# A change to a kernel

A Trainium2 kernel in raw Bass for eight cores. Each change is traced through the code before it is run; then its result is given, and at the end why.

## The inputs

From the reference program:

~~~python
kernel_name = 'mk_seq_postln_d1_jaxref_1024_264e7f'
def setup_inputs(seed: int = 0):
    np.random.seed(seed)
    _w = jnp.asarray
    def _L0_attn_setup():
        import jax, jax.numpy as jnp
        import numpy as np
        B, S, D, H = (2, 2048, 1024, 16)
        DK = D // H
        THETA = 10000.0
        def _rope_tables(seq_len, d_k, theta):
            pos = jnp.arange(seq_len, dtype=jnp.float32)
            dim = jnp.arange(0, d_k, 2, dtype=jnp.float32)
            inv_freq = 1.0 / theta ** (dim / d_k)
            angle = pos[:, None] * inv_freq[None, :]
            angle = jnp.repeat(angle, 2, axis=-1)
            return (jnp.cos(angle), jnp.sin(angle))
        def _apply_rope(x, cos, sin):
            x1 = x[..., ::2]
            x2 = x[..., 1::2]
            x_perm = jnp.stack([-x2, x1], axis=-1).reshape(x.shape)
            return x * cos + x_perm * sin
        key = jax.random.key(seed)
        ks = jax.random.split(key, 5)
        std = np.sqrt(2.0 / (D + D)).astype(np.float32)
        return {'x': jax.random.normal(ks[0], (B, S, D), dtype=jnp.float32), 'Wq': jax.random.normal(ks[1], (D, D), dtype=jnp.float32) * std, 'Wk': jax.random.normal(ks[2], (D, D), dtype=jnp.float32) * std, 'Wv': jax.random.normal(ks[3], (D, D), dtype=jnp.float32) * std, 'Wo': jax.random.normal(ks[4], (D, D), dtype=jnp.float32) * std}
    _L0_attn_in = _L0_attn_setup()
    def _L0_ffn_setup():
        import jax, jax.numpy as jnp
        import numpy as np
        def _binarize(w):
            alpha = jax.lax.stop_gradient(jnp.mean(jnp.abs(w), axis=1, keepdims=True))
            bw = alpha * jnp.sign(w)
            return w + jax.lax.stop_gradient(bw - w)
        key = jax.random.key(seed)
        k1, k2, k3, k4, k5 = jax.random.split(key, 5)
        D, H = (1024, 4096)
        x = jax.random.normal(k1, (64, 196, D), dtype=jnp.float32)
        w1 = jax.random.normal(k2, (H, D), dtype=jnp.float32) * 0.02
        b1 = jax.random.normal(k3, (H,), dtype=jnp.float32) * 0.02
        w2 = jax.random.normal(k4, (D, H), dtype=jnp.float32) * 0.02
        b2 = jax.random.normal(k5, (D,), dtype=jnp.float32) * 0.02
        return {'x': x, 'w1': w1, 'b1': b1, 'w2': w2, 'b2': b2}
    _L0_ffn_in = _L0_ffn_setup()
    _d = {
        "L0_attn_x": _L0_attn_in["x"],
        "L0_attn_Wq": _L0_attn_in["Wq"],
        "L0_attn_Wk": _L0_attn_in["Wk"],
        "L0_attn_Wv": _L0_attn_in["Wv"],
        "L0_attn_Wo": _L0_attn_in["Wo"],
        "L0_ffn_w1": _L0_ffn_in["w1"],
        "L0_ffn_b1": _L0_ffn_in["b1"],
        "L0_ffn_w2": _L0_ffn_in["w2"],
        "L0_ffn_b2": _L0_ffn_in["b2"],
    }
    _x0 = _d["L0_attn_x"]
    _d["L0_attn_x"] = jax.random.normal(jax.random.fold_in(jax.random.key(seed), 1), (16, 2048, 1024), dtype=_x0.dtype)
    del _x0
    return _d
~~~

## The kernel

This version passes the check below. Parts that the changes do not touch are left out, as marked.

~~~python
import contextlib
import math
import numpy as np
import ml_dtypes
import concourse.bass as bass
import concourse.mybir as mybir
F32 = mybir.dt.float32
BF16 = mybir.dt.bfloat16
AF = mybir.ActivationFunctionType
ALU = mybir.AluOpType
AX = mybir.AxisListType
LN_EPS = 1e-5
NEG_BIG = -1.0e30
NSEQ, S, D, H, DK, FF = 2, 2048, 1024, 16, 64, 4096
THETA = 10000.0
NPAIR, NT, NDC, NFC, NBLK = 8, 16, 8, 32, 4
SCALE = 1.0 / math.sqrt(DK)
NPT = 4
STEPS = [(P, Ts, k) for P in range(NSEQ * NPAIR) for Ts in range(NBLK) for k in range(4 * Ts + 4)]
NST = len(STEPS)
PER = NST // (NSEQ * NPAIR)
def first_step(P, Ts):
    return P * PER + 2 * Ts * (Ts + 1)
def last_step(P, Ts):
    return first_step(P, Ts) + 4 * Ts + 3
def unit_mms(u):
    return {"N": 2, "B": 1, "T": 4, "Z": 1}.get(u[0], 8)
def fill_units():
    out = []
    for P in range(NSEQ * NPAIR):
        for b in range(NBLK):
            due, rel = first_step(P, b) - 9, (P - 1) * PER
            if P == 7:
                due = 6 * PER + 7 + 6 * b
            if P == 0:
# ... lines 36 to 38 left out
    for s in range(NSEQ):
        for h in range(2):
            for t in range(NT):
                P = 8 * s + 4 * h
# ... lines 43 to 47 left out
                if (s, h) == (1, 1):
                    due, rel = min(due, 10 * PER + 20 + 3 * t), 8 * PER + 32
                if s == 0 and h == 0 and t < 4:
                    due = -1
                out.append((due, rel, ("V", s, h, t)))
    for q in range(4):
        out.append((76 + 64 * q, 72 + 64 * q, ("A", q)))
    for n in range(NSEQ * NT):
        s, t = n // NT, n % NT
        at = 8 * PER + 16 + 16 * t if s == 0 else last_step(15, t // 4) + 10
        due = at + 8 if s == 0 else 700 + 4 * t
        out += [(due, at, ("W", s, t, 0)), (due + 8 - 7 * s, at, ("W", s, t, 1)),
                (due + 20 - 17 * s, at, ("T", s, t, 0)), (due + 22 - 18 * s, at, ("T", s, t, 1))]
    return sorted(out, key=lambda x: x[0])
def make_plan():
    plan, later, seq = [], [], [0]
    ended, forced = {}, set()
    order = fill_units()
    def at(tick, what):
        seq[0] += 1
        later.append((tick, seq[0], what))
        later.sort(key=lambda x: x[:2])
    def flush(tick):
        while later and later[0][0] <= tick:
            plan.append(later.pop(0)[2])
    def done(u, tick):
        kind = u[0]
        ended[u] = tick
        if kind in "QK":
            plan.append(("qk_evict", u))
            plan.append(("swap", u))
            at(tick + 5, ("rope", u))
            if kind == "K" and u[2] == 3 and u[1] + 2 < NSEQ * NPAIR:
                at(tick + 1, ("wqk_load", u[1] + 2))
            if kind == "K" and u[1] == 7:
# ... lines 83 to 87 left out
            plan.append(("n_reduce", u))
        elif kind == "B":
            plan.append(("n_bound", u))
        elif kind == "V":
            plan.append(("v_evict", u))
            if u[3] == NT - 1 and u[1:3] != (1, 1):
                at(tick + 2, ("wv_load", u[1] + u[2], 1 - u[2]))
        elif kind == "A":
            plan.append(("a_evict", u))
            if u[1] < 3:
                i = 8 * u[1] + 8
                at(max(tick + 1, 16 + 8 * i), ("w1_prep", i))
                at(max(tick + 5, 20 + 8 * i), ("w1_store", i))
        elif kind == "W":
            plan.append(("w_add", u))
            if u[3] == 1:
                n = u[1] * NT + u[2]
                at(tick + 1, ("ln_mean", u))
                at(tick + 3, ("ln_norm", u))
                if n + 2 < NSEQ * NT:
                    at(tick + 6, ("xres_load", n + 2))
                if u[1:3] == (0, 15):
                    at(max(tick + 1, last_step(15, 0) + 8), ("aw_load", 1, 0))
                    at(max(tick + 1, last_step(15, 1) + 8), ("aw_load", 1, 1))
                if u[1:3] in ((1, 3), (1, 7)):
                    Ts = 2 + u[2] // 4
                    at(max(tick + 1, last_step(15, Ts) + 8), ("aw_load", 1, Ts))
                if u[1:3] == (1, 15):
                    for q in range(4, 8):
                        at(tick + 1, ("bw2_load", q))
        elif kind == "T":
            plan.append(("t_evict", u))
            if u[3] == 1:
                at(tick + 2, ("t_store", u))
        elif kind == "Z":
            plan.append(("z_evict", u))
            if u[1] == 1:
                at(tick + 1, ("bw1_load", 2))
    def ready(due, rel, u, n):
# ... lines 127 to 137 left out
        if u[0] == "W" and m >= 2:
            return ("T", (m - 2) // NT, (m - 2) % NT, 1) in ended
        if u[0] == "T":
            return ended.get(("W", u[1], u[2], 1), n) <= n - 7
        return True
    def whole(u, tick):
        order[:] = [x for x in order if x[2] != u]
        for i in range(unit_mms(u)):
            plan.append(("fill", u, i))
        done(u, tick)
    plan.append(("x_load", 0, 0))
    plan.append(("wqk_load", 0))
    plan.append(("wv_load", 0, 0))
    for b in range(1, NBLK):
        plan.append(("x_load", 0, b))
    plan.append(("wqk_load", 1))
    for u in (("Q", 0, 0), ("K", 0, 0)):
        whole(u, 0)
    for t in range(2):
        whole(("V", 0, 0, t), 0)
    whole(("N", 0, 0), 0)
    whole(("V", 0, 0, 2), 0)
    flush(6)
    whole(("V", 0, 0, 3), 0)
    whole(("B", 0, 0), 0)
    for i in range(NFC):
        at(12 + 8 * i, ("w1_load", i))
        if i % 8 or i == 0:
            at(16 + 8 * i, ("w1_prep", i))
            at(20 + 8 * i, ("w1_store", i))
        n = 12 * PER + 4 + 19 * i // 4
        at(n, ("w2_load", i))
        at(n + 6, ("w2_prep", i))
        at(n + 10, ("w2_store", i))
    at(8 * PER + 2, ("wo_load",))
    for Ts in range(NBLK):
# ... lines 174 to 179 left out
    def emit_fill(n, count):
        nonlocal open_unit, i_mm
        made = 0
        while made < count:
            if open_unit is None:
                held = False
                for x in order:
                    if ready(*x, n) and not (held and x[2][0] in "QKV"):
                        open_unit, i_mm = x[2], 0
                        order.remove(x)
                        break
                    held = held or x[2][0] in "QKV"
                if open_unit is None:
                    break
            plan.append(("fill", open_unit, i_mm))
            i_mm += 1
            made += 1
            if i_mm == unit_mms(open_unit):
                done(open_unit, n)
                open_unit = None
        return made
    held_pv = None
    for n in range(NST + 2):
        flush(n)
        if n < NST:
            P, Ts, k = STEPS[n]
            if k == 0:
# ... lines 207 to 210 left out
                        if u not in ended:
                            forced.add(u)
                            whole(u, n)
                want = [("rope", ("Q", P, Ts)), ("rope", ("K", P, Ts))]
                while any(w in [x[2] for x in later] for w in want):
                    plan.append(later.pop(0)[2])
            plan.append(("score", n))
        rest = unit_mms(open_unit) - i_mm if open_unit else 0
        rate, total = 3.0 if n >= 600 else 0.0, rest
        for due, rel, u in order:
# ... lines 221 to 224 left out
        want = credit
# ... lines 226 to 229 left out
        if n >= 2:
# ... lines 231 to 237 left out
                plan.append(("pv", n - 2))
            if n - 2 == last_step(P, Ts):
                plan.append(("group", P, Ts))
                at(n + 4, ("group_out", P, Ts))
    if open_unit:
        emit_fill(NST + 2, unit_mms(open_unit) - i_mm)
    tick = NST + 4
# ... lines 245 to 250 left out
    for u in range(8):
        for fc in range(NFC):
            plan.append(("f1", u, fc))
            if u == 0:
                tick += 2
                flush(tick)
                emit_fill(tick, 12)
        while u == 0 and (order or open_unit):
            tick += 2
            flush(tick)
            emit_fill(tick, 12)
        flush(10 ** 9)
# ... lines 263 to 276 left out
SEM_NAMES = (
    "c_cos0", "c_sin0", "c_cos1", "c_sin1", "c_small", "c_b2", "v_one", "v_ones",
    "x_ld0", "x_ld1", "x_ld2", "x_ld3", "wqk_ld0", "wqk_ld1", "wv_ld", "wo_ld",
    "fill_done", "fill_free0", "fill_free1", "score", "prob", "pv",
    "raw_ev", "swap0", "swap1", "swap2", "swap3", "square", "rope_cos", "rope_sin", "rope",
    "n_max", "n_rhs", "n_bc", "n_kk", "n_prod", "n_sq", "n_root", "bound", "v_ev",
    "num_ev", "den_ln", "den_inv", "att", "att_st0", "att_st1",
    "w1_ld0", "w1_ld1", "w1_ld2", "w1_sign", "w1_acc", "w1_neg", "w1_st0", "w1_st1", "a1_ev",
# ... lines 285 to 292 left out
def build_program():
    nc = bass.Bass("TRN2", target_bir_lowering=False)
    def ext(name, shape, dt=F32):
        return nc.dram_tensor(name, shape, dt, kind="ExternalInput").ap()
    def scratch(name, shape, dt):
        return nc.dram_tensor(name, shape, dt, kind="Internal").ap()
# ... lines 299 to 308 left out
    cosd = ext("cosd", [128, S], BF16)
    sind = ext("sind", [128, S], BF16)
# ... lines 311 to 314 left out
    y = nc.dram_tensor("y", [NSEQ, S, D], F32, kind="ExternalOutput").ap()
# ... lines 316 to 318 left out
    x2_d = scratch("x2_d", [NSEQ * NT, 128, D], F32)
    x2t_d = scratch("x2t_d", [NSEQ * NT, 128, D], BF16)
    AR = nc.alloc_sbuf_tensor("AR", [128, 105472], BF16).ap()
    def area(at, size, dt=BF16):
        a = AR[:, at // 2:(at + size) // 2]
        return a if dt == BF16 else a.bitcast(dt)
# ... lines 325 to 327 left out
    vbuf = [area(49152 + 24576 * h, 24576) for h in range(2)]
    q_fm = [area(98304 + 8192 * i, 4096) for i in range(2)]
    k_fm = [area(98304 + 8192 * i + 4096, 4096) for i in range(2)]
    raw = [area(114688 + 1024 * i, 1024) for i in range(4)]
    swp = [area(118784 + 1024 * i, 1024) for i in range(4)]
    rt = [area(122880 + 1024 * i, 1024) for i in range(2)]
    sqb = [area(124928 + 1024 * i, 1024) for i in range(2)] + [
        area(206848 + 1024 * i, 1024) for i in range(2)]
    pt = [area(126976 + 2048 * i, 2048) for i in range(NPT)]
# ... lines 337 to 341 left out
    xres = [area(169984 + 4096 * i, 4096, F32) for i in range(2)]
    ybuf = [area(178176 + 4096 * i, 4096, F32) for i in range(2)]
# ... lines 344 to 348 left out
    cosb = area(194560, 4096)
    sinb = area(198656, 4096)
    b2s = area(202752, 4096, F32)
# ... lines 352 to 361 left out
    def small(name, shape, dt):
        return nc.alloc_sbuf_tensor(name, shape, dt).ap()
# ... lines 364 to 380 left out
    psS = nc.alloc_psum_tensor("psS", [128, 2048], F32).ap()
    psP = nc.alloc_psum_tensor("psP", [128, 1024], F32).ap()
    psF = nc.alloc_psum_tensor("psF", [128, 1024], F32).ap()
    def v_tile(h, t):
        return vbuf[h][:, t * 768:(t + 1) * 768]
    plan = make_plan()
    units, qk_no, v_no, n_no, b_no = {}, {}, {}, {}, {}
    for ev in plan:
# ... lines 389 to 408 left out
    n_fill = len(units)
    def bank(u):
        i = units[u] % 2
        return psF[:, i * 512:(i + 1) * 512]
    stack = contextlib.ExitStack()
    SEM = {name: stack.enter_context(nc.semaphore(name)) for name in SEM_NAMES}
    def sync_prog(e):
        for dst, src in ((ident, identd), (sel, seld), (sel4, sel4d), (maskt, masktd), (b1s, b1r)):
            e.dma_start(out=dst, in_=src).then_inc(SEM["c_small"], 16)
        for i, c in enumerate((slice(0, 512), slice(512, S))):
            e.dma_start(out=cosb[:, c], in_=cosd[:, c]).then_inc(SEM["c_cos%d" % i], 16)
            e.dma_start(out=sinb[:, c], in_=sind[:, c]).then_inc(SEM["c_sin%d" % i], 16)
        for ev in plan:
            what = ev[0]
            if what == "swap":
                i = qk_no[ev[1]]
                if i == 8:
                    e.dma_start(out=b2s, in_=b2b).then_inc(SEM["c_b2"], 16)
                e.wait_ge(SEM["raw_ev"], i + 1)
                if i >= 4:
                    e.wait_ge(SEM["rope_sin"], i - 3)
                for to, frm in ((0, 32), (32, 0), (64, 96), (96, 64)):
                    e.dma_start(out=swp[i % 4][to:to + 32, :], in_=raw[i % 4][frm:frm + 32, :]
                                ).then_inc(SEM["swap%d" % (i % 4)], 16)
            elif what == "group_out":
                g = ev[1] * NBLK + ev[2]
                P, Ts = ev[1], ev[2]
                e.wait_ge(SEM["att"], g + 1)
# ... lines 437 to 450 left out
            elif what == "aw_load":
# ... lines 452 to 456 left out
                if s == 1 and i == 1 and Ts == 1:
                    e.wait_ge(SEM["pv"], last_step(11, 3) + 1)
                before = (s, Ts - 1 - s) if Ts - 1 - s >= 0 else (0, 3) if s == 1 and i == 0 else None
                if before:
# ... lines 461 to 464 left out
            elif what == "xres_load":
                n = ev[1]
                if n >= 2:
                    e.wait_ge(SEM["res_add"], 2 * n - 2)
                    e.wait_ge(SEM["x2_st%d" % (n % 2)], 16 * (n // 2))
                else:
                    e.wait_ge(SEM["w1_st0"], 16 * 16)
                    e.wait_ge(SEM["w1_st1"], 16 * 16)
                    e.wait_ge(SEM["a1_ev"], 4)
                e.dma_start(out=xres[n % 2], in_=xs[n // NT, (n % NT) * 128:(n % NT + 1) * 128, :]
                            ).then_inc(SEM["xres_ld%d" % (n % 2)], 16)
            elif what == "ln_norm":
                n = ev[1][1] * NT + ev[1][2]
                e.wait_ge(SEM["x2_b2"], n + 1)
                e.dma_start(out=x2_d[n], in_=xres[n % 2]).then_inc(SEM["x2_st%d" % (n % 2)], 16)
            elif what == "t_store":
                n = ev[1][1] * NT + ev[1][2]
                e.wait_ge(SEM["t_ev"], 2 * n + 2)
                e.dma_start(out=x2t_d[n], in_=x2t[n % 2]).then_inc(SEM["t_st%d" % (n % 2)], 16)
            elif what == "bw1_load":
                q = ev[1]
                if q < 2:
                    e.wait_ge(SEM["w1_st0"], 16 * 16)
                    e.wait_ge(SEM["w1_st1"], 16 * 16)
                    e.wait_ge(SEM["fill_done"], max(last_use[(1, 2 * q)], last_use[(1, 2 * q + 1)]))
                elif q == 2:
                    e.wait_ge(SEM["fill_done"], units[("Z", 1)] + 1)
# ... lines 492 to 507 left out
            elif what == "x2f_load":
# ... lines 509 to 511 left out
                if u == 0:
                    e.wait_ge(SEM["rope"], 2 * NSEQ * NPAIR * NBLK)
                elif u == 1:
                    e.wait_ge(SEM["t_st0"], 16 * NT)
# ... lines 516 to 521 left out
            elif what == "w2_load":
                i = ev[1]
                if i == 0:
                    e.wait_ge(SEM["pv"], last_step(11, 3) + 1)
                if i >= 3:
                    e.wait_ge(SEM["w2_sign"], i - 2)
# ... lines 528 to 533 left out
            elif what == "xr_load":
                n = 4 * ev[1] + ev[2]
                e.wait_ge(SEM["x2_st%d" % (n % 2)], 16 * (n // 2 + 1))
                if n < 2:
                    e.wait_ge(SEM["x2_st0"], 16 * NT)
                    e.wait_ge(SEM["x2_st1"], 16 * NT)
                else:
                    e.wait_ge(SEM["f_add"], n - 1)
                e.dma_start(out=xres[n % 2], in_=x2_d[n]).then_inc(SEM["xr_ld%d" % (n % 2)], 16)
            elif what == "f_out":
                n = 4 * ev[1] + ev[2]
                e.wait_ge(SEM["f_x"], n + 1)
                e.dma_start(out=y[n // NT, (n % NT) * 128:(n % NT + 1) * 128, :],
                            in_=ybuf[n % 2]).then_inc(SEM["y_st%d" % (n % 2)], 16)
        e.wait_ge(SEM["y_st0"], 16 * NT)
        e.wait_ge(SEM["y_st1"], 16 * NT)
    def pool_prog(e):
# ... lines 551 to 557 left out
        for ev in plan:
# ... lines 559 to 564 left out
            elif what == "wqk_load":
                P = ev[1]
# ... lines 567 to 577 left out
            elif what == "swap":
                u = ev[1]
                i = qk_no[u]
                e.wait_ge(SEM["raw_ev"], i + 1)
                if i >= 4:
                    e.wait_ge(SEM["fill_done"], units[("N",) + qk_units[i - 4][1:]] + 1)
                e.tensor_tensor(sqb[i % 4], raw[i % 4], raw[i % 4], ALU.mult).then_inc(
                    SEM["square"], 1)
            elif what == "rope":
                i = qk_no[ev[1]]
                b = ev[1][2]
                if ev[1][1] == 0 and b < 2:
                    e.wait_ge(SEM["c_sin%d" % b], 16)
                e.wait_ge(SEM["swap%d" % (i % 4)], 64 * (i // 4 + 1))
                if i >= 1:
                    e.wait_ge(SEM["rope"], i)
                e.tensor_tensor(rt[1], swp[i % 4], sinb[:, b * 512:(b + 1) * 512],
                                ALU.mult).then_inc(SEM["rope_sin"], 1)
            elif what == "n_bound":
                i = b_no[ev[1]]
                P, b = ev[1][1], ev[1][2]
                e.wait_ge(SEM["n_sq"], i + 1)
                if i > 0:
                    e.wait_ge(SEM["bound"], i)
                e.tensor_tensor(nroot, nsq, half, ALU.pow).then_inc(SEM["n_root"], 1)
                e.wait_ge(SEM["n_root"], i + 1)
                if P >= 2:
                    e.wait_ge(SEM["prob"], last_step(P - 2, b) + 1)
                c = (P % 2) * 4 + b
                e.tensor_scalar(bia[:, c:c + 1], nroot, -SCALE, None, ALU.mult).then_inc(
                    SEM["bound"], 1)
            elif what == "group_out":
# ... lines 610 to 612 left out
                if g >= 2:
                    e.wait_ge(SEM["att_st%d" % (g % 2)], 16 * (g // 2))
                e.tensor_tensor(aob[g % 2], numb[g % 2], denb[g % 2], ALU.mult).then_inc(
                    SEM["att"], 1)
            elif what == "ln_mean":
                n = ev[1][1] * NT + ev[1][2]
                o = 2 * (n % 2)
                e.wait_ge(SEM["ln_mv"], n + 1)
                e.tensor_scalar(rstd[:, o:o + 1], mv[:, o + 1:o + 2], LN_EPS, None,
                                ALU.add).then_inc(SEM["ln_eps"], 1)
                e.wait_ge(SEM["ln_eps"], n + 1)
                e.tensor_tensor(rstd[:, o + 1:o + 2], rstd[:, o:o + 1], mhalf, ALU.pow).then_inc(
                    SEM["ln_rstd"], 1)
            elif what == "w2_prep":
                i = ev[1]
                if i > 0:
                    e.wait_ge(SEM["w2_abs"], i + 1)
                    if i > 1:
                        e.wait_ge(SEM["w2_acc"], i - 1)
                    e.tensor_tensor(w2acc, w2acc, w2abs, ALU.add).then_inc(SEM["w2_acc"], 1)
            elif what == "ln_norm":
                n = ev[1][1] * NT + ev[1][2]
                e.wait_ge(SEM["ln_x"], n + 1)
                if n >= 2:
                    e.wait_ge(SEM["fill_done"], units[("T", (n - 2) // NT, (n - 2) % NT, 1)] + 1)
                e.tensor_copy(x2bf[n % 2], ybuf[n % 2]).then_inc(SEM["x2_bf"], 1)
                if n == 0:
                    e.wait_ge(SEM["c_b2"], 16)
                e.tensor_tensor(xres[n % 2], ybuf[n % 2], b2s, ALU.add).then_inc(SEM["x2_b2"], 1)
            elif what == "f_out":
                n = 4 * ev[1] + ev[2]
                o = 2 * (n % 2)
                e.wait_ge(SEM["f_mv"], n + 1)
                e.tensor_scalar(rstd[:, o:o + 1], mv[:, o + 1:o + 2], LN_EPS, None,
                                ALU.add).then_inc(SEM["f_eps"], 1)
                e.wait_ge(SEM["f_eps"], n + 1)
                e.tensor_tensor(rstd[:, o + 1:o + 2], rstd[:, o:o + 1], mhalf, ALU.pow).then_inc(
                    SEM["f_rstd"], 1)
    def pe_prog(e):
# ... lines 652 to 654 left out
        for ev in plan:
            what = ev[0]
            if what == "fill":
# ... lines 658 to 678 left out
                elif kind == "N":
                    j = qk_no[("QK"[i],) + u[1:]]
                    e.wait_ge(SEM["square"], j + 1)
                    mm = e.matmul(ps[32 * i:32 * i + 32, :], sel, sqb[j % 4], start=True, stop=True)
                elif kind == "B":
# ... lines 684 to 794 left out
    def act_prog(e):
        e.wait_ge(SEM["v_one"], 5)
        for ev in plan:
# ... lines 798 to 812 left out
            elif what == "group":
                g = ev[1] * NBLK + ev[2]
                e.wait_ge(SEM["pv"], last_step(ev[1], ev[2]) + 1)
                if g >= 2:
                    e.wait_ge(SEM["att"], g - 1)
# ... lines 818 to 824 left out
            elif what == "t_evict" and ev[1][1] == 1:
# ... lines 826 to 828 left out
                if hf == 0:
                    e.wait_ge(SEM["t_st%d" % (t % 2)], 16 * ((NT + t) // 2))
                e.copy(x2t[t % 2][:, hf * 512:(hf + 1) * 512], bank(u)).then_inc(
                    SEM["fill_free%d" % (units[u] % 2)], 1)
                e.wait_ge(SEM["fill_free%d" % (units[u] % 2)], units[u] // 2 + 1)
# ... lines 834 to 846 left out
            elif what == "f1":
# ... lines 848 to 854 left out
                elif n == 8:
                    e.wait_ge(SEM["rope"], 2 * NSEQ * NPAIR * NBLK)
                elif n == 20:
                    e.wait_ge(SEM["pv"], NST)
                    e.wait_ge(SEM["att"], NSEQ * NPAIR * NBLK)
                e.activation(h_fm[fc], psS[:, (fc % 4) * 512:(fc % 4 + 1) * 512], AF.Gelu,
                             bias=b1s[:, fc:fc + 1], scale=a1[:, fc:fc + 1]).then_inc(
                    SEM["gelu"], 1)
    def dve_prog(e):
# ... lines 864 to 867 left out
        def free(u):
            return SEM["fill_free%d" % (units[u] % 2)]
        for ev in plan:
            what = ev[0]
            if what == "qk_evict":
                u = ev[1]
                i = qk_no[u]
                e.wait_ge(SEM["fill_done"], units[u] + 1)
                if i >= 4:
                    e.wait_ge(SEM["rope"], i - 3)
                    e.wait_ge(SEM["square"], i - 3)
                e.tensor_copy(raw[i % 4], bank(u)).then_inc(SEM["raw_ev"], 1)
                e.wait_ge(SEM["raw_ev"], i + 1)
                e.sem_inc(free(u), 1)
            elif what == "rope":
                w, P, b = ev[1]
                i = qk_no[ev[1]]
                if i >= 1:
                    e.wait_ge(SEM["rope"], i)
                if P == 0 and b < 2:
                    e.wait_ge(SEM["c_cos%d" % b], 16)
                e.tensor_tensor(rt[0], raw[i % 4], cosb[:, b * 512:(b + 1) * 512],
                                ALU.mult).then_inc(SEM["rope_cos"], 1)
                e.wait_ge(SEM["rope_sin"], i + 1)
                e.wait_ge(SEM["rope_cos"], i + 1)
                if P >= 2:
                    e.wait_ge(SEM["score"], last_step(P - 2, 3) + 1)
                dst = (q_fm if w == "Q" else k_fm)[P % 2]
                e.tensor_tensor(dst[:, b * 512:(b + 1) * 512], rt[0], rt[1], ALU.add).then_inc(
                    SEM["rope"], 1)
            elif what == "n_reduce":
                u = ev[1]
                i = n_no[u]
                e.wait_ge(SEM["fill_done"], units[u] + 1)
                if i >= 1:
                    e.wait_ge(SEM["n_rhs"], i)
                e.reduce_max(nmax, bank(u)[0:64, :], axis=AX.X).then_inc(SEM["n_max"], 1)
                e.wait_ge(SEM["n_max"], i + 1)
                e.sem_inc(free(u), 1)
                if i >= 2:
                    e.wait_ge(SEM["n_bc"], i - 1)
                e.tensor_scalar(nrhs[i % 2], sel4, nmax, None, ALU.mult).then_inc(
                    SEM["n_rhs"], 1)
            elif what == "n_bound":
# ... lines 912 to 916 left out
                if i > 0:
                    e.wait_ge(SEM["n_root"], i)
                if b == 0:
                    e.tensor_copy(kk[P % 2][:, 0:2], ps[:, 2:4]).then_inc(SEM["n_kk"], 1)
                else:
                    e.tensor_tensor(kk[P % 2][:, 2 * b:2 * b + 2], ps[:, 2:4],
                                    kk[P % 2][:, 2 * b - 2:2 * b], ALU.max).then_inc(SEM["n_kk"], 1)
                e.wait_ge(SEM["n_kk"], i + 1)
                e.tensor_tensor(prod, ps[:, 0:2], kk[P % 2][:, 2 * b:2 * b + 2],
                                ALU.mult).then_inc(free(u), 1)
                e.wait_ge(free(u), units[u] // 2 + 1)
                e.tensor_tensor(nsq, prod[:, 0:1], prod[:, 1:2], ALU.max).then_inc(SEM["n_sq"], 1)
                e.wait_ge(SEM["n_sq"], i + 1)
            elif what == "v_evict":
# ... lines 931 to 935 left out
                if s == 1:
                    e.wait_ge(SEM["pv"], last_step(4 * h + 3, 3) + 1)
                dst = v_tile(h, t).rearrange("p (r c i) -> p r c i", c=3, i=64)[:, :, 0::2, :]
                e.tensor_copy(dst, bank(u).rearrange("p (r c i) -> p r c i", c=2, i=64)).then_inc(
                    SEM["v_ev"], 1)
                e.wait_ge(SEM["v_ev"], v_no[u] + 1)
                e.sem_inc(free(u), 1)
            elif what == "group":
                g = ev[1] * NBLK + ev[2]
                e.wait_ge(SEM["pv"], last_step(ev[1], ev[2]) + 1)
                if g >= 2:
                    e.wait_ge(SEM["att"], g - 1)
# ... lines 948 to 951 left out
            elif what == "w1_prep":
                i = ev[1]
                e.wait_ge(SEM["w1_ld%d" % (i % 3)], 16 * (i // 3 + 1))
                if i % 8 == 0:
                    if i:
                        e.wait_ge(SEM["a1_ev"], i // 8)
                    e.scalar_tensor_tensor(w1acc, w1f[i % 3], -1.0, w1f[i % 3], ALU.mult,
                                           ALU.max).then_inc(SEM["w1_acc"], 1)
                else:
                    e.wait_ge(SEM["w1_acc"], i)
# ... lines 962 to 973 left out
            elif what == "w_add":
# ... lines 975 to 978 left out
                if hf == 0:
                    e.wait_ge(SEM["xres_ld%d" % (n % 2)], 16 * (n // 2 + 1))
                    if n >= 2:
                        e.wait_ge(SEM["x2_b2"], n - 1)
                c = slice(hf * 512, (hf + 1) * 512)
                e.tensor_tensor(ybuf[n % 2][:, c], bank(u), xres[n % 2][:, c], ALU.add).then_inc(
                    SEM["res_add"], 1)
                e.wait_ge(SEM["res_add"], 2 * n + hf + 1)
                e.sem_inc(free(u), 1)
                o = 12 * (n % 2) + 6 * hf
                e.bn_stats(bst[:, o:o + 6], ybuf[n % 2][:, c]).then_inc(SEM["ln_st"], 1)
            elif what == "ln_mean":
                n = ev[1][1] * NT + ev[1][2]
# ... lines 992 to 998 left out
            elif what == "ln_norm":
# ... lines 1000 to 1003 left out
                e.tensor_scalar(ybuf[n % 2], ybuf[n % 2], mv[:, o:o + 1], rstd[:, o + 1:o + 2],
                                ALU.subtract, ALU.mult).then_inc(SEM["ln_x"], 1)
            elif what == "t_evict" and ev[1][1] == 0:
                u = ev[1]
                t, hf = u[2], u[3]
                e.wait_ge(SEM["fill_done"], units[u] + 1)
                if hf == 0 and t >= 2:
                    e.wait_ge(SEM["t_st%d" % (t % 2)], 16 * (t // 2))
                e.tensor_copy(x2t[t % 2][:, hf * 512:(hf + 1) * 512], bank(u)).then_inc(
                    SEM["t_ev"], 1)
                e.wait_ge(SEM["t_ev"], 2 * t + hf + 1)
                e.sem_inc(free(u), 1)
            elif what == "w2_prep":
# ... lines 1017 to 1022 left out
                e.scalar_tensor_tensor(w2abs if i else w2acc, w2f[i % 3], -1.0, w2f[i % 3],
                                       ALU.mult, ALU.max).then_inc(SEM["w2_abs"], 1)
            elif what == "z_evict":
                u = ev[1]
# ... lines 1027 to 1031 left out
            elif what == "f_out":
# ... lines 1033 to 1036 left out
                if n >= 2:
                    e.wait_ge(SEM["y_st%d" % (n % 2)], 16 * (n // 2))
                else:
                    e.wait_ge(SEM["x2_bf"], NSEQ * NT)
                    e.wait_ge(SEM["x2_b2"], NSEQ * NT)
                e.tensor_tensor(yb, (psP, psF)[j % 2], alpha2, ALU.mult).then_inc(SEM["f_mul"], 1)
                e.wait_ge(SEM["f_mul"], n + 1)
                e.wait_ge(SEM["xr_ld%d" % (n % 2)], 16 * (n // 2 + 1))
                e.tensor_tensor(yb, yb, xres[n % 2], ALU.add).then_inc(SEM["f_add"], 1)
                e.wait_ge(SEM["f_add"], n + 1)
                for hf in range(2):
# ... lines 1048 to 1055 left out
                e.tensor_scalar(yb, yb, mv[:, o:o + 1], rstd[:, o + 1:o + 2], ALU.subtract,
                                ALU.mult).then_inc(SEM["f_x"], 1)
                e.wait_ge(SEM["f_x"], n + 1)
    with stack:
# ... lines 1060 to 1066 left out
def host_prep(n_cores, L0_attn_x, L0_attn_Wq, L0_attn_Wk, L0_attn_Wv, L0_attn_Wo, L0_ffn_w1,
# ... lines 1068 to 1077 left out
    def pair_slices(w):
        return np.ascontiguousarray(
            w[perm].reshape(NPAIR, 128, NDC, 128).transpose(0, 3, 2, 1)).reshape(NPAIR, 128, -1)
# ... lines 1081 to 1083 left out
    cos = np.tile(np.cos(ang), (4, 1))
# ... lines 1085 to 1100 left out
        cosd=cos.astype(ml_dtypes.bfloat16), sind=sin.astype(ml_dtypes.bfloat16),
# ... lines 1102 to 1113 left out
        maps.append(dict(shared, xs=xc, xp=xp.reshape(NSEQ, NBLK, 128, -1)))
    return maps
def kernel(**inputs):
    from concourse.bass_utils import run_bass_kernel_spmd
    nc, _ = build_program()
    in_maps = host_prep(8, **inputs)
    res = run_bass_kernel_spmd(nc, in_maps, core_ids=list(range(8)))
    return np.concatenate([r["y"] for r in res.results], axis=0)
~~~

## The check

Each version is built for the chip and then run in the instruction-level simulator with its race detector on. The run must end, and the outputs must be finite and agree with the reference within bounds. A version can fail by a data race, a semaphore race, a deadlock, NaN or inf, wrong values, a read of memory that it has not written, or a refusal by the build. The simulator fills memory that was never written with NaN and refuses most reads of bytes that still belong to an earlier tile.

## Change 1, to the kernel above

~~~diff
--- before.py
+++ after.py
@@ -29,7 +29,7 @@
     out = []
     for P in range(NSEQ * NPAIR):
         for b in range(NBLK):
-            due, rel = first_step(P, b) - 9, (P - 1) * PER
+            due, rel = first_step(P, b) - 13, (P - 1) * PER
             if P == 7:
                 due = 6 * PER + 7 + 6 * b
             if P == 0:
@@ -48,13 +48,13 @@
                 if (s, h) == (1, 1):
                     due, rel = min(due, 10 * PER + 20 + 3 * t), 8 * PER + 32
                 if s == 0 and h == 0 and t < 4:
-                    due = -1
+                    due = 1
                 out.append((due, rel, ("V", s, h, t)))
     for q in range(4):
         out.append((76 + 64 * q, 72 + 64 * q, ("A", q)))
     for n in range(NSEQ * NT):
         s, t = n // NT, n % NT
-        at = 8 * PER + 16 + 16 * t if s == 0 else last_step(15, t // 4) + 10
+        at = 8 * PER + 16 + 16 * t if s == 0 else last_step(15, t // 4) + 18
         due = at + 8 if s == 0 else 700 + 4 * t
         out += [(due, at, ("W", s, t, 0)), (due + 8 - 7 * s, at, ("W", s, t, 1)),
                 (due + 20 - 17 * s, at, ("T", s, t, 0)), (due + 22 - 18 * s, at, ("T", s, t, 1))]
@@ -76,7 +76,9 @@
         if kind in "QK":
             plan.append(("qk_evict", u))
             plan.append(("swap", u))
-            at(tick + 5, ("rope", u))
+            at(tick + 4, ("rope_cos", u))
+            at(tick + 5, ("rope_sin", u))
+            at(tick + 8, ("rope", u))
             if kind == "K" and u[2] == 3 and u[1] + 2 < NSEQ * NPAIR:
                 at(tick + 1, ("wqk_load", u[1] + 2))
             if kind == "K" and u[1] == 7:
@@ -88,6 +90,7 @@
             plan.append(("n_reduce", u))
         elif kind == "B":
             plan.append(("n_bound", u))
+            at(tick + 2, ("n_root", u))
         elif kind == "V":
             plan.append(("v_evict", u))
             if u[3] == NT - 1 and u[1:3] != (1, 1):
@@ -97,28 +100,31 @@
             if u[1] < 3:
                 i = 8 * u[1] + 8
                 at(max(tick + 1, 16 + 8 * i), ("w1_prep", i))
-                at(max(tick + 5, 20 + 8 * i), ("w1_store", i))
+                at(max(tick + 8, 24 + 8 * i), ("w1_store", i))
         elif kind == "W":
             plan.append(("w_add", u))
             if u[3] == 1:
                 n = u[1] * NT + u[2]
                 at(tick + 1, ("ln_mean", u))
-                at(tick + 3, ("ln_norm", u))
+                at(tick + 2, ("ln_root", u))
+                at(tick + 4, ("ln_norm", u))
+                at(tick + 5, ("ln_out", u))
+                at(tick + 9, ("ln_store", u))
                 if n + 2 < NSEQ * NT:
-                    at(tick + 6, ("xres_load", n + 2))
+                    at(tick + 2, ("xres_load", n + 2))
                 if u[1:3] == (0, 15):
-                    at(max(tick + 1, last_step(15, 0) + 8), ("aw_load", 1, 0))
-                    at(max(tick + 1, last_step(15, 1) + 8), ("aw_load", 1, 1))
+                    at(max(tick + 1, last_step(15, 0) + 14), ("aw_load", 1, 0))
+                    at(max(tick + 1, last_step(15, 1) + 14), ("aw_load", 1, 1))
                 if u[1:3] in ((1, 3), (1, 7)):
                     Ts = 2 + u[2] // 4
-                    at(max(tick + 1, last_step(15, Ts) + 8), ("aw_load", 1, Ts))
+                    at(max(tick + 1, last_step(15, Ts) + 14), ("aw_load", 1, Ts))
                 if u[1:3] == (1, 15):
                     for q in range(4, 8):
                         at(tick + 1, ("bw2_load", q))
         elif kind == "T":
             plan.append(("t_evict", u))
             if u[3] == 1:
-                at(tick + 2, ("t_store", u))
+                at(tick + 4, ("t_store", u))
         elif kind == "Z":
             plan.append(("z_evict", u))
             if u[1] == 1:
@@ -138,7 +144,7 @@
         if u[0] == "W" and m >= 2:
             return ("T", (m - 2) // NT, (m - 2) % NT, 1) in ended
         if u[0] == "T":
-            return ended.get(("W", u[1], u[2], 1), n) <= n - 7
+            return ended.get(("W", u[1], u[2], 1), n) <= n - 8
         return True
     def whole(u, tick):
         order[:] = [x for x in order if x[2] != u]
@@ -148,23 +154,21 @@
     plan.append(("x_load", 0, 0))
     plan.append(("wqk_load", 0))
     plan.append(("wv_load", 0, 0))
-    for b in range(1, NBLK):
-        plan.append(("x_load", 0, b))
-    plan.append(("wqk_load", 1))
     for u in (("Q", 0, 0), ("K", 0, 0)):
         whole(u, 0)
-    for t in range(2):
-        whole(("V", 0, 0, t), 0)
+    plan.append(("x_load", 0, 1))
     whole(("N", 0, 0), 0)
-    whole(("V", 0, 0, 2), 0)
-    flush(6)
-    whole(("V", 0, 0, 3), 0)
+    flush(8)
     whole(("B", 0, 0), 0)
+    flush(2)
+    plan.append(("x_load", 0, 2))
+    plan.append(("x_load", 0, 3))
+    plan.append(("wqk_load", 1))
     for i in range(NFC):
         at(12 + 8 * i, ("w1_load", i))
         if i % 8 or i == 0:
             at(16 + 8 * i, ("w1_prep", i))
-            at(20 + 8 * i, ("w1_store", i))
+            at(24 + 8 * i, ("w1_store", i))
         n = 12 * PER + 4 + 19 * i // 4
         at(n, ("w2_load", i))
         at(n + 6, ("w2_prep", i))
@@ -211,7 +215,7 @@
                         if u not in ended:
                             forced.add(u)
                             whole(u, n)
-                want = [("rope", ("Q", P, Ts)), ("rope", ("K", P, Ts))]
+                want = [("rope", ("Q", P, Ts)), ("rope", ("K", P, Ts)), ("n_root", ("B", P, Ts))]
                 while any(w in [x[2] for x in later] for w in want):
                     plan.append(later.pop(0)[2])
             plan.append(("score", n))
@@ -238,7 +242,8 @@
                 plan.append(("pv", n - 2))
             if n - 2 == last_step(P, Ts):
                 plan.append(("group", P, Ts))
-                at(n + 4, ("group_out", P, Ts))
+                at(n + 5, ("group_out", P, Ts))
+                at(n + 8, ("group_store", P, Ts))
     if open_unit:
         emit_fill(NST + 2, unit_mms(open_unit) - i_mm)
     tick = NST + 4
@@ -252,11 +257,11 @@
         for fc in range(NFC):
             plan.append(("f1", u, fc))
             if u == 0:
-                tick += 2
+                tick += 3
                 flush(tick)
                 emit_fill(tick, 12)
         while u == 0 and (order or open_unit):
-            tick += 2
+            tick += 3
             flush(tick)
             emit_fill(tick, 12)
         flush(10 ** 9)
@@ -278,7 +283,7 @@
     "c_cos0", "c_sin0", "c_cos1", "c_sin1", "c_small", "c_b2", "v_one", "v_ones",
     "x_ld0", "x_ld1", "x_ld2", "x_ld3", "wqk_ld0", "wqk_ld1", "wv_ld", "wo_ld",
     "fill_done", "fill_free0", "fill_free1", "score", "prob", "pv",
-    "raw_ev", "swap0", "swap1", "swap2", "swap3", "square", "rope_cos", "rope_sin", "rope",
+    "raw_ev", "swap0", "swap1", "swap2", "swap3", "swap4", "square", "rope_cos", "rope_sin", "rope",
     "n_max", "n_rhs", "n_bc", "n_kk", "n_prod", "n_sq", "n_root", "bound", "v_ev",
     "num_ev", "den_ln", "den_inv", "att", "att_st0", "att_st1",
     "w1_ld0", "w1_ld1", "w1_ld2", "w1_sign", "w1_acc", "w1_neg", "w1_st0", "w1_st1", "a1_ev",
@@ -328,9 +333,8 @@
     vbuf = [area(49152 + 24576 * h, 24576) for h in range(2)]
     q_fm = [area(98304 + 8192 * i, 4096) for i in range(2)]
     k_fm = [area(98304 + 8192 * i + 4096, 4096) for i in range(2)]
-    raw = [area(114688 + 1024 * i, 1024) for i in range(4)]
-    swp = [area(118784 + 1024 * i, 1024) for i in range(4)]
-    rt = [area(122880 + 1024 * i, 1024) for i in range(2)]
+    raw = [area(114688 + 1024 * i, 1024) for i in range(5)]
+    swp = [area(119808 + 1024 * i, 1024) for i in range(5)]
     sqb = [area(124928 + 1024 * i, 1024) for i in range(2)] + [
         area(206848 + 1024 * i, 1024) for i in range(2)]
     pt = [area(126976 + 2048 * i, 2048) for i in range(NPT)]
@@ -415,9 +419,8 @@
     def sync_prog(e):
         for dst, src in ((ident, identd), (sel, seld), (sel4, sel4d), (maskt, masktd), (b1s, b1r)):
             e.dma_start(out=dst, in_=src).then_inc(SEM["c_small"], 16)
-        for i, c in enumerate((slice(0, 512), slice(512, S))):
-            e.dma_start(out=cosb[:, c], in_=cosd[:, c]).then_inc(SEM["c_cos%d" % i], 16)
-            e.dma_start(out=sinb[:, c], in_=sind[:, c]).then_inc(SEM["c_sin%d" % i], 16)
+        e.dma_start(out=cosb[:, 0:512], in_=cosd[:, 0:512]).then_inc(SEM["c_cos0"], 16)
+        e.dma_start(out=sinb[:, 0:512], in_=sind[:, 0:512]).then_inc(SEM["c_sin0"], 16)
         for ev in plan:
             what = ev[0]
             if what == "swap":
@@ -425,12 +428,15 @@
                 if i == 8:
                     e.dma_start(out=b2s, in_=b2b).then_inc(SEM["c_b2"], 16)
                 e.wait_ge(SEM["raw_ev"], i + 1)
-                if i >= 4:
-                    e.wait_ge(SEM["rope_sin"], i - 3)
+                if i == 2:
+                    e.dma_start(out=cosb[:, 512:S], in_=cosd[:, 512:S]).then_inc(SEM["c_cos1"], 16)
+                    e.dma_start(out=sinb[:, 512:S], in_=sind[:, 512:S]).then_inc(SEM["c_sin1"], 16)
+                if i >= 5:
+                    e.wait_ge(SEM["rope"], i - 4)
                 for to, frm in ((0, 32), (32, 0), (64, 96), (96, 64)):
-                    e.dma_start(out=swp[i % 4][to:to + 32, :], in_=raw[i % 4][frm:frm + 32, :]
-                                ).then_inc(SEM["swap%d" % (i % 4)], 16)
-            elif what == "group_out":
+                    e.dma_start(out=swp[i % 5][to:to + 32, :], in_=raw[i % 5][frm:frm + 32, :]
+                                ).then_inc(SEM["swap%d" % (i % 5)], 16)
+            elif what == "group_store":
                 g = ev[1] * NBLK + ev[2]
                 P, Ts = ev[1], ev[2]
                 e.wait_ge(SEM["att"], g + 1)
@@ -466,17 +472,16 @@
                 n = ev[1]
                 if n >= 2:
                     e.wait_ge(SEM["res_add"], 2 * n - 2)
-                    e.wait_ge(SEM["x2_st%d" % (n % 2)], 16 * (n // 2))
                 else:
                     e.wait_ge(SEM["w1_st0"], 16 * 16)
                     e.wait_ge(SEM["w1_st1"], 16 * 16)
                     e.wait_ge(SEM["a1_ev"], 4)
                 e.dma_start(out=xres[n % 2], in_=xs[n // NT, (n % NT) * 128:(n % NT + 1) * 128, :]
                             ).then_inc(SEM["xres_ld%d" % (n % 2)], 16)
-            elif what == "ln_norm":
+            elif what == "ln_store":
                 n = ev[1][1] * NT + ev[1][2]
                 e.wait_ge(SEM["x2_b2"], n + 1)
-                e.dma_start(out=x2_d[n], in_=xres[n % 2]).then_inc(SEM["x2_st%d" % (n % 2)], 16)
+                e.dma_start(out=x2_d[n], in_=ybuf[n % 2]).then_inc(SEM["x2_st%d" % (n % 2)], 16)
             elif what == "t_store":
                 n = ev[1][1] * NT + ev[1][2]
                 e.wait_ge(SEM["t_ev"], 2 * n + 2)
@@ -535,8 +540,7 @@
                 n = 4 * ev[1] + ev[2]
                 e.wait_ge(SEM["x2_st%d" % (n % 2)], 16 * (n // 2 + 1))
                 if n < 2:
-                    e.wait_ge(SEM["x2_st0"], 16 * NT)
-                    e.wait_ge(SEM["x2_st1"], 16 * NT)
+                    e.wait_ge(SEM["res_add"], 2 * NSEQ * NT)
                 else:
                     e.wait_ge(SEM["f_add"], n - 1)
                 e.dma_start(out=xres[n % 2], in_=x2_d[n]).then_inc(SEM["xr_ld%d" % (n % 2)], 16)
@@ -581,19 +585,17 @@
                 e.wait_ge(SEM["raw_ev"], i + 1)
                 if i >= 4:
                     e.wait_ge(SEM["fill_done"], units[("N",) + qk_units[i - 4][1:]] + 1)
-                e.tensor_tensor(sqb[i % 4], raw[i % 4], raw[i % 4], ALU.mult).then_inc(
+                e.tensor_tensor(sqb[i % 4], raw[i % 5], raw[i % 5], ALU.mult).then_inc(
                     SEM["square"], 1)
-            elif what == "rope":
+            elif what == "rope_sin":
                 i = qk_no[ev[1]]
                 b = ev[1][2]
                 if ev[1][1] == 0 and b < 2:
                     e.wait_ge(SEM["c_sin%d" % b], 16)
-                e.wait_ge(SEM["swap%d" % (i % 4)], 64 * (i // 4 + 1))
-                if i >= 1:
-                    e.wait_ge(SEM["rope"], i)
-                e.tensor_tensor(rt[1], swp[i % 4], sinb[:, b * 512:(b + 1) * 512],
+                e.wait_ge(SEM["swap%d" % (i % 5)], 64 * (i // 5 + 1))
+                e.tensor_tensor(swp[i % 5], swp[i % 5], sinb[:, b * 512:(b + 1) * 512],
                                 ALU.mult).then_inc(SEM["rope_sin"], 1)
-            elif what == "n_bound":
+            elif what == "n_root":
                 i = b_no[ev[1]]
                 P, b = ev[1][1], ev[1][2]
                 e.wait_ge(SEM["n_sq"], i + 1)
@@ -614,7 +616,7 @@
                     e.wait_ge(SEM["att_st%d" % (g % 2)], 16 * (g // 2))
                 e.tensor_tensor(aob[g % 2], numb[g % 2], denb[g % 2], ALU.mult).then_inc(
                     SEM["att"], 1)
-            elif what == "ln_mean":
+            elif what == "ln_root":
                 n = ev[1][1] * NT + ev[1][2]
                 o = 2 * (n % 2)
                 e.wait_ge(SEM["ln_mv"], n + 1)
@@ -630,7 +632,7 @@
                     if i > 1:
                         e.wait_ge(SEM["w2_acc"], i - 1)
                     e.tensor_tensor(w2acc, w2acc, w2abs, ALU.add).then_inc(SEM["w2_acc"], 1)
-            elif what == "ln_norm":
+            elif what == "ln_out":
                 n = ev[1][1] * NT + ev[1][2]
                 e.wait_ge(SEM["ln_x"], n + 1)
                 if n >= 2:
@@ -638,7 +640,8 @@
                 e.tensor_copy(x2bf[n % 2], ybuf[n % 2]).then_inc(SEM["x2_bf"], 1)
                 if n == 0:
                     e.wait_ge(SEM["c_b2"], 16)
-                e.tensor_tensor(xres[n % 2], ybuf[n % 2], b2s, ALU.add).then_inc(SEM["x2_b2"], 1)
+                e.wait_ge(SEM["x2_bf"], n + 1)
+                e.tensor_tensor(ybuf[n % 2], ybuf[n % 2], b2s, ALU.add).then_inc(SEM["x2_b2"], 1)
             elif what == "f_out":
                 n = 4 * ev[1] + ev[2]
                 o = 2 * (n % 2)
@@ -873,28 +876,30 @@
                 u = ev[1]
                 i = qk_no[u]
                 e.wait_ge(SEM["fill_done"], units[u] + 1)
-                if i >= 4:
-                    e.wait_ge(SEM["rope"], i - 3)
-                    e.wait_ge(SEM["square"], i - 3)
-                e.tensor_copy(raw[i % 4], bank(u)).then_inc(SEM["raw_ev"], 1)
+                if i >= 5:
+                    e.wait_ge(SEM["rope"], i - 4)
+                e.tensor_copy(raw[i % 5], bank(u)).then_inc(SEM["raw_ev"], 1)
                 e.wait_ge(SEM["raw_ev"], i + 1)
                 e.sem_inc(free(u), 1)
+            elif what == "rope_cos":
+                w, P, b = ev[1]
+                i = qk_no[ev[1]]
+                e.wait_ge(SEM["square"], i + 1)
+                e.wait_ge(SEM["swap%d" % (i % 5)], 64 * (i // 5 + 1))
+                if P == 0 and b < 2:
+                    e.wait_ge(SEM["c_cos%d" % b], 16)
+                e.tensor_tensor(raw[i % 5], raw[i % 5], cosb[:, b * 512:(b + 1) * 512],
+                                ALU.mult).then_inc(SEM["rope_cos"], 1)
             elif what == "rope":
                 w, P, b = ev[1]
                 i = qk_no[ev[1]]
-                if i >= 1:
-                    e.wait_ge(SEM["rope"], i)
-                if P == 0 and b < 2:
-                    e.wait_ge(SEM["c_cos%d" % b], 16)
-                e.tensor_tensor(rt[0], raw[i % 4], cosb[:, b * 512:(b + 1) * 512],
-                                ALU.mult).then_inc(SEM["rope_cos"], 1)
                 e.wait_ge(SEM["rope_sin"], i + 1)
                 e.wait_ge(SEM["rope_cos"], i + 1)
                 if P >= 2:
                     e.wait_ge(SEM["score"], last_step(P - 2, 3) + 1)
                 dst = (q_fm if w == "Q" else k_fm)[P % 2]
-                e.tensor_tensor(dst[:, b * 512:(b + 1) * 512], rt[0], rt[1], ALU.add).then_inc(
-                    SEM["rope"], 1)
+                e.tensor_tensor(dst[:, b * 512:(b + 1) * 512], raw[i % 5], swp[i % 5],
+                                ALU.add).then_inc(SEM["rope"], 1)
             elif what == "n_reduce":
                 u = ev[1]
                 i = n_no[u]
@@ -979,7 +984,7 @@
                 if hf == 0:
                     e.wait_ge(SEM["xres_ld%d" % (n % 2)], 16 * (n // 2 + 1))
                     if n >= 2:
-                        e.wait_ge(SEM["x2_b2"], n - 1)
+                        e.wait_ge(SEM["x2_st%d" % (n % 2)], 16 * (n // 2))
                 c = slice(hf * 512, (hf + 1) * 512)
                 e.tensor_tensor(ybuf[n % 2][:, c], bank(u), xres[n % 2][:, c], ALU.add).then_inc(
                     SEM["res_add"], 1)
@@ -1037,8 +1042,7 @@
                 if n >= 2:
                     e.wait_ge(SEM["y_st%d" % (n % 2)], 16 * (n // 2))
                 else:
-                    e.wait_ge(SEM["x2_bf"], NSEQ * NT)
-                    e.wait_ge(SEM["x2_b2"], NSEQ * NT)
+                    e.wait_ge(SEM["x2_st%d" % n], 16 * NT)
                 e.tensor_tensor(yb, (psP, psF)[j % 2], alpha2, ALU.mult).then_inc(SEM["f_mul"], 1)
                 e.wait_ge(SEM["f_mul"], n + 1)
                 e.wait_ge(SEM["xr_ld%d" % (n % 2)], 16 * (n // 2 + 1))
~~~

### Trace

**Step 1. Hunks, in order.**
- `fill_units`: the base due of Q/K/N/B is `first_step - 13`; the first four V units due at 1; s=1 W release at `last_step + 18`.
- `done`: `rope` splits into `rope_cos` (+4), `rope_sin` (+5) and `rope` (+8). B gains `n_root` (+2). W gains `ln_root`, `ln_out` and `ln_store`. `xres_load` moves to +2, `aw_load` to +14, `t_store` to +4.
- `ready`: T now needs W at least 8 ticks old.
- Preamble: V units are no longer emitted whole; x and wqk loads move; `flush(8)`, then `flush(2)`.
- Step loop: `want` gains `n_root`; `group_out` is +5 and `group_store` +8. Tail ticks advance by 3.
- Memory: `raw` and `swp` get five slots, `rt` goes, and `swap4` is added.
- Sync: the cos/sin remainder loads at i == 2; x2 is stored from `ybuf`; some waits change.
- Pool: sin in place in `swp`, `b2s` added in place in `ybuf`.
- DVE: cos in place in `raw`; waits of `w_add` and `f_out` change.

**Step 2. Bytes.** `raw` runs 114688 + 5·1024 = 119808, where `swp` starts. `swp` ends at 119808 + 5120 = 124928, where `sqb[0]` starts. The old `rt` bytes 122880 to 124928 now belong to `swp`. No printed line uses `rt` any more. The areas abut without overlap.

**Step 3. Can `raw` be overwritten in place too early?** `rope_cos` waits `square >= i + 1` and `swap%d >= 64 * (i // 5 + 1)`. For i = 0 these are square 1 and swap0 at 64, which is four DMAs of 16. For i = 7 they are square 8 and swap2 at 128. Both readers of `raw`, the Pool square and the swap DMAs, have then finished. The Trainium skill's DMA page says only the full count means that all data has landed. Four DMAs share one semaphore, but the wait takes their whole sum, and the next use of that semaphore, i + 5, starts after `rope >= i + 1`. No partial count can meet it.

**Step 4. Slot reuse.** `qk_evict` i = 5 waits `rope >= 1`, which is rope 0, the last reader of `raw[0]` and `swp[0]`. Swap 5 waits the same. The dropped `square` wait is implied by rope_cos 0, which rope 0 waited for. `rope` waits `rope_sin >= i + 1` and `rope_cos >= i + 1`, so the same-engine read after write has its semaphore, as the Trainium skill's VectorE page demands. These orders close.

**Step 5. Can DVE block on its own later rope?** `qk_evict` i needs rope i-5 earlier in the DVE stream. In the preamble i = 0 and 1 end at tick 0, and `flush(8)` emits cos Q, cos K, sin Q, sin K, rope Q, rope K. Later, five Q/K units are 40 matmuls, against an 8-tick rope delay. The fill total is about three per tick, and the `want` loop also pops ropes before a block's first score. Away from P == 0 and P == 7, block due times 4, 8 and 12 ticks apart do not put five Q/K units ahead of one rope at such a rate. The P == 0 due lines and the credit lines are left out, so this is likely and not proved.

**Step 6. Cos/sin remainder.** It is issued at i == 2, which should be Q(0,1), before its swap DMAs. For P == 0, b = 1 both `rope_cos` and `rope_sin` wait c_cos1 or c_sin1 at 16. Blocks 2 and 3 follow on the same in-order queues. Block 0 reads only columns 0:512, under c_cos0 and c_sin0. Every byte has a writer first.

**Step 7. `n_root`.** The first B ends at tick 0, and `flush(2)` emits its root. DVE `n_bound` i waits `n_root >= i`. A cycle would need two B units within two ticks, with a Pool item between them needing later DVE work. A block's Q, K, N and B make 19 matmuls, so the ordinary rate likely keeps B units apart. `want` names `("n_root", ("B", P, Ts))`, the same tuple as `at(tick + 2, ("n_root", u))`, so the bias precedes its score. Its `prob` wait on P-2 is covered by rel `(P - 1) * PER`.

**Step 8. LayerNorm buffers.** `xres` is now only read by `w_add`. `xres_load(m)` waits `res_add >= 2m - 2`; for m = 2 that is 2, both halves of tile 0. Dropping the x2_st wait is sound, because the store no longer reads `xres`. In `ybuf`, `ln_out` copies to `x2bf`, waits `x2_bf >= n + 1`, then adds b2 in place. `ln_store` waits `x2_b2 >= n + 1`. `w_add` n = 2 waits `x2_st0 >= 16`, so store 0 has finished reading; n = 31 waits x2_st1 at 240, stores 1 to 29 of that parity. Stores of one parity cannot overlap, so no count mixes.

**Step 9. Can `w_add` wait on a store that never comes?** T starts at W + 8 and W(n+2) needs T(n,1) ended, so `w_add` n+2 may come near `ln_store` at W + 9. Sync runs it independently; it needs `ln_out` (+5) and DVE `ln_norm` (+4), both earlier. `ln_out`'s wait on T(n-2,1) is met, since W(n) required that unit. `ln_root` (+2) follows `ln_mean` (+1). No cycle appears.

**Step 10. Tail.** `xr_load` n < 2 waits `res_add >= 64`: 32 tiles of two halves, all reads of `xres`. Its x2_st wait covers the x2_d row. `f_out` n < 2 waits x2_st0 or x2_st1 at 256, 16 stores of 16, so `ybuf` is free; the x2_bf reads precede those stores.

**Step 11. Groups and w1.** `group_out` is +5 and `group_store` +8; the group two later is at least 12 ticks on, so `att >= g - 1` is reachable. `aw_load` at last_step + 14 follows the store at last_step + 10. A w1 store of i-2 is at 8 + 8i, before prep i at 16 + 8i. Prep 8 stays before prep 9 (tick 88) provided A 0 ends before tick 87; it is due at 76.

**Step 12. V tiles.** The first four now come from the ordinary order with due 1, while pv 0 is issued at n = 3. The lines before `plan.append(("pv", n - 2))` are left out, so whether they force a missing V unit is not visible. Due 1 should raise the rate enough.

**Step 13. Weighing.** No data or semaphore race was found. The riskiest new access is the in-place cos write to `raw`, closed by the square and full swap waits of `rope_cos`. What remains is plan order at the start, V before pv and rope before five evictions, where a fault would be a deadlock. The forecast is a pass.

Verdict before the run: it passes the check (chance of passing: 82 in 100).

### Result

The version passed the check. It also gave the right result on a Trainium2 chip.

## Why change 1 passed

A near version deadlocked:

~~~text
DeadlockException: Deadlock detected!
simulate(): machine quiescent with 5 timeline(s) still parked — deadlock:
  Core 0: PE waits for PL, PL waits for DVE, DVE waits for PE.
  Core 0: PE is stuck at I-9586 (EventSemaphore, just before kernel.py:672): x_ld2 (Sem110) is 0 and must be >= 16. PL I-21885 (DMACopy, kernel.py:568) would add 16, but comes 6 instructions after I-21879, where PL is stuck; 1 more instruction would add to it.
[cut]
~~~

From that version to this one:

~~~diff
--- before.py
+++ after.py
@@ -162,7 +162,7 @@
     whole(("B", 0, 0), 0)
     flush(2)
-    at(1, ("x_load", 0, 2))
-    at(4, ("x_load", 0, 3))
-    at(6, ("wqk_load", 1))
+    plan.append(("x_load", 0, 2))
+    plan.append(("x_load", 0, 3))
+    plan.append(("wqk_load", 1))
     for i in range(NFC):
         at(12 + 8 * i, ("w1_load", i))
~~~

The start of the plan could most easily have broken. Each engine program walks `plan` in order and blocks at its own waits, so a load that Pool must issue has to stand ahead of any Pool wait that needs the PE fill reading it. That rule comes from the code and the message.

In this version `plan.append(("x_load", 0, 2))` and its two neighbours stand before the step loop, so all ordinary fills come later in every stream.

The near version had `at(1, ("x_load", 0, 2))` after `flush(2)`. No printed line releases it until the loop's `flush(1)`; `flush(0)` does not, so the fills of step n = 0 precede it. A Q/K unit finished there also appends `swap`, whose Pool square waits `raw_ev`; DVE's `qk_evict` waits `fill_done`, which needs PE.

The message shows that ring: PE holds at `x_ld2` (0, needs 16), and the DMA I-21885 comes 6 instructions after I-21879, where Pool is stuck. That the Pool wait is such a square, and which fill PE holds at, is likely, not named: the PE wait lines and the P == 0 due lines are left out. The three loads are the whole printed difference.

The trace in hindsight. No step decided the point shown here: step 1 notes that x and wqk loads move, but no later step tests whether `x_load` precedes the fills. Step 13 lists what remains as "V before pv and rope before five evictions", leaving this risk out. The sharing of `raw` and `swp` is closed soundly in steps 3 and 4.

Step 8 is false at "`xres` is now only read by `w_add`": `f_out` also reads it, in `e.tensor_tensor(yb, yb, xres[n % 2], ALU.add)`; the `xr_ld` wait in `f_out` orders that read after its load, and the `f_add` wait in `xr_load` orders the slot's next load after the read, neither of which step 10 names.

Steps 5, 7 and 12 rested on left-out due and credit lines or an estimated rate, and step 6 on a guessed unit. The run ended and the chip's result was right, which settles those order doubts for this plan.

To carry over. When a change moves or delays a load in a plan that several engines walk in order, check that the load stands before every wait, on its issuing engine, that depends on the work that reads it; a queued tick that waits for the loop's `flush` comes after the fills of earlier ticks.
